# A change to a kernel

A Trainium2 kernel in Tile for eight cores. Each change is traced through the code before it is run; then its result is given, and at the end why.

## The reference

~~~python
import numpy as np
import jax
import jax.numpy as jnp
def _softmax(x, axis=-1):
    return jax.nn.softmax(x, axis=axis)
def _gelu(x):
    return jax.nn.gelu(x, approximate=True)
def _silu(x):
    return jax.nn.silu(x)
def _sigmoid(x):
    return jax.nn.sigmoid(x)
def _layernorm(x, axis=-1, eps=1e-05):
    m = jnp.mean(x, axis=axis, keepdims=True)
    v = jnp.var(x, axis=axis, keepdims=True)
    return (x - m) / jnp.sqrt(v + eps)
def _scatter_add(tgt, idx, src, axis=0):
    return tgt.at[idx].add(src)
def _segment_sum(src, seg, n):
    return jax.ops.segment_sum(src, seg, n)
kernel_name = 'mk_adj_resnorm_d1_adj_r2_368dfd'
def setup_float32(seed: int=0):
    np.random.seed(seed)
    _w = jnp.asarray
    def _rec_inputs():
        import jax
        import jax.numpy as jnp
        _gk = jax.random.key(0)
        x = -0.0005963 + 1.001 * jax.random.normal(jax.random.fold_in(_gk, 1), (2048, 256), jnp.float32)
        _a = jax.random.bernoulli(jax.random.fold_in(_gk, 2), 0.0078125, (2048, 2048))
        _a = jnp.logical_or(_a, jnp.swapaxes(_a, -1, -2))
        _a = jnp.logical_or(_a, jnp.eye(2048, dtype=bool))
        _af = _a.astype(jnp.float32)
        adj = _af
        return (x, adj)
    x, adj = _rec_inputs()
    def _L0_gnn_setup():
        import jax, jax.numpy as jnp
        import numpy as np
        N = 3072
        D_IN = 256
        D_OUT = 256
        DENSITY = 0.005
        key = jax.random.key(0)
        ks = jax.random.split(key, 12)
        x = jax.random.normal(ks[0], (N, D_IN), dtype=jnp.float32)
        adj_a = (jax.random.uniform(ks[1], (N, N)) < DENSITY).astype(jnp.float32)
        adj_b = (jax.random.uniform(ks[2], (N, N)) < DENSITY).astype(jnp.float32)
        W_sa = jax.random.normal(ks[3], (D_IN, D_OUT), dtype=jnp.float32) * (1.414 / np.sqrt(D_IN + D_OUT))
        a_sa = jax.random.normal(ks[4], (1, 2 * D_OUT), dtype=jnp.float32) * (1.414 / np.sqrt(1 + 2 * D_OUT))
        stdv = 1.0 / np.sqrt(D_OUT)
        W_gcnb = jax.random.uniform(ks[5], (D_IN, D_OUT), minval=-stdv, maxval=stdv, dtype=jnp.float32)
        b_gcnb = jax.random.uniform(ks[6], (D_OUT,), minval=-stdv, maxval=stdv, dtype=jnp.float32)
        s = 1.0 / np.sqrt(2 * D_IN)
        Wa = jax.random.uniform(ks[7], (1, 2 * D_IN), minval=-s, maxval=s, dtype=jnp.float32)
        ba = jax.random.uniform(ks[8], (1,), minval=-s, maxval=s, dtype=jnp.float32)
        Wb = jax.random.uniform(ks[9], (1, 2 * D_IN), minval=-s, maxval=s, dtype=jnp.float32)
        bb = jax.random.uniform(ks[10], (1,), minval=-s, maxval=s, dtype=jnp.float32)
        return {'x': x, 'adj_a': adj_a, 'adj_b': adj_b, 'W_sa': W_sa, 'a_sa': a_sa, 'W_gcnb': W_gcnb, 'b_gcnb': b_gcnb, 'Wa': Wa, 'ba': ba, 'Wb': Wb, 'bb': bb}
    _L0_gnn_all = _L0_gnn_setup()
    _L0_gnn_in = {k: v for k, v in _L0_gnn_all.items() if k in ('W_sa', 'a_sa', 'W_gcnb', 'b_gcnb', 'Wa', 'ba', 'Wb', 'bb')}
    del _L0_gnn_all
    return {'x': x, 'adj': adj, 'L0_gnn_W_sa': _L0_gnn_in['W_sa'], 'L0_gnn_a_sa': _L0_gnn_in['a_sa'], 'L0_gnn_W_gcnb': _L0_gnn_in['W_gcnb'], 'L0_gnn_b_gcnb': _L0_gnn_in['b_gcnb'], 'L0_gnn_Wa': _L0_gnn_in['Wa'], 'L0_gnn_ba': _L0_gnn_in['ba'], 'L0_gnn_Wb': _L0_gnn_in['Wb'], 'L0_gnn_bb': _L0_gnn_in['bb']}
def reference_float32(x, adj, L0_gnn_W_sa, L0_gnn_a_sa, L0_gnn_W_gcnb, L0_gnn_b_gcnb, L0_gnn_Wa, L0_gnn_ba, L0_gnn_Wb, L0_gnn_bb):
    import jax
    import jax.numpy as jnp
    def _L0_gnn_ref(x, adj_a, adj_b, W_sa, a_sa, W_gcnb, b_gcnb, Wa, ba, Wb, bb):
        import jax, jax.numpy as jnp
        import numpy as np
        N = 3072
        D_IN = 256
        D_OUT = 256
        DENSITY = 0.005
        type_sum_a = adj_a @ x
        type_sum_b = adj_b @ x
        attn_a = jax.nn.sigmoid(jnp.concatenate([type_sum_a, x], axis=1) @ Wa.T + ba)
        attn_b = jax.nn.sigmoid(jnp.concatenate([type_sum_b, x], axis=1) @ Wb.T + bb)
        h = x @ W_sa
        Hd = h.shape[1]
        s_left = h @ a_sa[0, :Hd]
        s_right = h @ a_sa[0, Hd:]
        scores = s_left[:, None] + s_right[None, :]
        e = jnp.where(adj_a != 0, jnp.exp(-jax.nn.leaky_relu(scores, 0.01)), 0.0)
        attn = e / (jnp.sum(e, axis=1, keepdims=True) + 1e-05)
        x_a = attn @ h
        x_b = adj_b @ (x @ W_gcnb) + b_gcnb
        return jax.nn.sigmoid(attn_a * x_a + attn_b * x_b)
    x = _layernorm(x + _L0_gnn_ref(x, adj, adj, L0_gnn_W_sa, L0_gnn_a_sa, L0_gnn_W_gcnb, L0_gnn_b_gcnb, L0_gnn_Wa, L0_gnn_ba, L0_gnn_Wb, L0_gnn_bb), axis=-1)
    return x
_drawn_inputs = setup_float32
def setup_float32(seed=0):
    import zlib
    import numpy as np
    out = dict(_drawn_inputs(seed))
    spreads = {}
    factors = {'L0_gnn_a_sa': 5.401, 'L0_gnn_b_gcnb': 8.0, 'L0_gnn_Wa': 4.394}
    for name, (base, spread) in spreads.items():
        noise = np.random.default_rng([zlib.crc32(name.encode()), seed]).standard_normal(out[name].shape)
        drawn = base * np.exp(spread * noise) if base else spread * noise
        out[name] = jnp.asarray(drawn.astype(out[name].dtype))
    for name, factor in factors.items():
        out[name] = (out[name] * factor).astype(out[name].dtype)
    return out
def setup_inputs():
    return {k: jnp.asarray(v).astype(jnp.bfloat16) for k, v in setup_float32(0).items()}
def reference(**inputs):
    out = reference_float32(**{k: v.astype(jnp.float32) for k, v in inputs.items()})
    return jax.tree.map(lambda v: v.astype(jnp.bfloat16), out)
~~~

## The kernel

This version passes the check below.

~~~python
import math
import concourse.bass as bass
import concourse.tile as tile
from concourse import mybir
from concourse.libnrt import ArmIdentity
from concourse.masks import make_identity
from concourse.replica_groups import get_dma_mask_from_physical, logical_to_physical_core_id
BF = mybir.dt.bfloat16
F32 = mybir.dt.float32
ACT = mybir.ActivationFunctionType
ALU = mybir.AluOpType
AX = mybir.AxisListType
P = 128
N = 2048
D = 256
R = 256
NT = N // P
NODE = 128
NWARM = 10
def input_shard_spec():
    return {"adj": (("core_a", "core_b", "hbm"), None)}
def kernel(tc, ins, outs):
    nc = tc.nc
    x, adj = ins["x"], ins["adj"]
    W_sa, a_sa = ins["L0_gnn_W_sa"], ins["L0_gnn_a_sa"]
    W_g, b_g = ins["L0_gnn_W_gcnb"], ins["L0_gnn_b_gcnb"]
    Wa, ba, Wb, bb = (ins["L0_gnn_" + k] for k in ("Wa", "ba", "Wb", "bb"))
    out = outs[0]
    PE, V, S, G = nc.tensor, nc.vector, nc.scalar, nc.gpsimd
    def mm(o, l, r, start=False, stop=False):
        PE.matmul(o, lhsT=l, rhs=r, start=start, stop=stop, skip_group_check=True)
    with (
        tc.sbuf_pool(name="sb", bufs=1) as sb,
        tc.psum_pool(name="ps", bufs=1) as ps,
        tc.manual_schedule(),
    ):
        wsa = sb.tile([P, 2, D], BF, name="wsa")
        acol = sb.tile([P, 4], BF, name="acol")
        arow = sb.tile([1, 2 * D], BF, name="arow")
        xown = sb.tile([P, 2, D], BF, name="xown")
        x_sb = sb.tile([P, NT, D], BF, name="x_sb")
        adj_sb = sb.tile([P, 2, N], BF, name="adj_sb")
        wgx = sb.tile([P, 2, D + 2], BF, name="wgx")
        brow = sb.tile([P, 2], BF, name="brow")
        bbc = sb.tile([P, D], BF, name="bbc")
        vb = sb.tile([P, 2, D], F32, name="vb")
        half = sb.tile([P, 1], F32, name="half")
        wc = sb.tile([P, 2, 4], BF, name="wc")
        wcol = sb.tile([P, 2, 4], BF, name="wcol")
        slp = sb.tile([P, 2, 2], BF, name="slp")
        ident = sb.tile([P, P], BF, name="ident")
        ones = sb.tile([P, R], BF, name="ones")
        mhalf = sb.tile([P, 2], F32, name="mhalf")
        lneps = sb.tile([P, 1], F32, name="lneps")
        every = [sb.tile([P, 7, D], BF, name=f"every{t}") for t in range(2)]
        mine = [sb.tile([P, D], BF, name=f"mine{t}") for t in range(2)]
        st = sb.tile([P, 2, 9], F32, name="st")
        junk = sb.tile([P, 1], F32, name="junk")
        sro = sb.tile([P, 2], F32, name="sro")
        srg = sb.tile([P, 8, 2], F32, name="srg")
        dhg = [sb.tile([P, 8, D + 2], BF, name=f"dhg{t}") for t in range(2)]
        def load_x(eng, lo, hi):
            eng.dma_start(out=x_sb[:, lo:hi, :], in_=x[P * lo : P * hi, :].rearrange("(t p) d -> p t d", p=P))
        def load_adj(eng, q):
            eng.dma_start(
                out=adj_sb[:, :, 512 * q : 512 * q + 512],
                in_=adj[:, 512 * q : 512 * q + 512].rearrange("(t p) j -> p t j", t=2),
            )
        nc.sync.dma_start(out=wsa[:], in_=W_sa.rearrange("(c p) d -> p c d", p=P))
        load_adj(nc.sync, 0)
        nc.sync.dma_start(out=arow[:], in_=a_sa[:, :])
        pid = S.partition_id()
        S.dma_start(out=xown[:], in_=x[bass.ds(pid * R, R), :].rearrange("(t p) d -> p t d", t=2))
        load_x(nc.sync, 0, 4)
        load_adj(nc.sync, 1)
        load_adj(nc.sync, 2)
        load_x(nc.sync, 4, 8)
        load_x(nc.sync, 8, 12)
        V.memset(ones[:], 1.0)
        V.memset(brow[:], 0.0)
        make_identity(nc, ident[:])
        G.memset(mhalf[:], -0.5)
        G.memset(half[:], 0.5)
        G.memset(lneps[:], math.log(1e-5))
        S.activation(junk[:], lneps[:], ACT.Exp)
        for t in range(2):
            V.memset(every[t][:], 0.0)
        V.memset(st[:, :, 6:8], 0.0)
        V.memset(st[:, :, 8:9], 4e-5 * D)
        pm = ps.tile([P, 512], F32, name="pm")
        psl = ps.tile([P, 512], F32, name="psl")
        pT = ps.tile([P, 2, R], F32, name="pT")
        pz = [ps.tile([P, 512], F32, name=f"pz{t}") for t in range(2)]
        def tr_tile(dt, name):
            return ps.tile([P, 1024 if dt == BF else 512], dt, name=name, tag="tr", bufs=3)
        adjT = sb.tile([P, NT, R], BF, name="adjT")
        e1 = sb.tile([P, NT, R], BF, name="e1")
        dm = sb.tile([P, NT, R], BF, name="dm")
        e2 = sb.tile([P, NT, R], BF, name="e2")
        down = sb.tile([P, 2], F32, name="down")
        dho = [sb.tile([P, D + 2], BF, name=f"dho{t}") for t in range(2)]
        xTo = sb.tile([P, 2, R], BF, name="xTo")
        eps = sb.tile([P, 2], F32, name="eps")
        wsaT = sb.tile([P, 2, D], BF, name="wsaT")
        Tb = sb.tile([P, 2, R], BF, name="Tb")
        gate = sb.tile([P, 2, 4], F32, name="gate")
        v1 = sb.tile([P, 2, D], F32, name="v1")
        rs = sb.tile([P, 2], F32, name="rs")
        x2 = sb.tile([P, 2, D], BF, name="x2")
        mv = sb.tile([P, 2, 2], F32, name="mv")
        rstd = sb.tile([P, 2], F32, name="rstd")
        z = [sb.tile([P, D], F32, name=f"z{t}") for t in range(2)]
        th = [sb.tile([P, D], BF, name=f"th{t}") for t in range(2)]
        y = [sb.tile([P, D], BF, name=f"y{t}") for t in range(2)]
        pas = {}
        def warm(n):
            for _ in range(n):
                mm(pz[1][:, 0:R], ones[:, 0:P], ones[:], start=True, stop=True)
        def nsr(j):
            return srg[:, j // 2, j % 2 : j % 2 + 1]
        def adj_transposes(q, lo=0, hi=4, into=None):
            dst = tr_tile(BF, f"pa{q}")[:] if into is None else into
            for u in range(lo, hi):
                pas[4 * q + u] = dst
                j = 4 * q + u
                for t in range(2):
                    PE.transpose(
                        dst[:, u * R + t * P : u * R + t * P + P], adj_sb[:, t, j * P : j * P + P], ident[:]
                    )
        def adj_evac(q, copy, lo=0, hi=4):
            copy(adjT[:, 4 * q + lo : 4 * q + hi, :].rearrange("p t i -> p (t i)"), pas[4 * q + lo][:, R * lo : R * hi])
        def t_mms(q, lo=0, hi=4):
            for j in range(4 * q + lo, 4 * q + hi):
                for c in range(2):
                    mm(pT[:, c, :], x_sb[:, j, c * P : c * P + P], adjT[:, j, :],
                       start=j == 0 and c == 0, stop=j == NT - 1)
        def p_mms(t, par, qs=range(4)):
            for j in (4 * q + 2 * u + par for q in qs for u in range(2)):
                mm(pz[t][:, 0 : D + 1], e2[:, j, t * P : t * P + P], dhg[par][:, j // 2, 0 : D + 1],
                   start=j == 0, stop=j == NT - 1)
        def exps(par, qs):
            for j in (4 * q + 2 * u + par for q in qs for u in range(2)):
                S.activation(e1[:, j, :], psl[:, 0:R], ACT.Exp, bias=nsr(j))
        def masks(q):
            js = slice(4 * q, 4 * q + 4)
            V.tensor_scalar(dm[:, js, :], adjT[:, js, :], 0.0, None, op0=ALU.not_equal)
        def mins(par, q):
            w = (slice(None), slice(4 * q + par, 4 * q + 4, 2), slice(None))
            V.tensor_tensor(e2[w], e1[w], dm[w], op=ALU.min)
        def own_rows(t):
            S.activation(dho[t][:, 0:D], pz[1][:, t * D : t * D + D], ACT.Copy, scale=down[:, t : t + 1])
            G.tensor_copy(dho[t][:, D : D + 2], down[:, t : t + 1].to_broadcast([P, 2]))
        def spread(t):
            return cc.remote_dma_broadcast_einops(
                dhg[t][:], dho[t][:], remote_sem=cc.sems[1 + t], repeat="R p f -> S p R f"
            )
        with tc.collective(replica_groups=[list(range(8))], shared_outs=[srg[:], dhg[0][:], dhg[1][:]], sems=3) as cc:
            for o, src in enumerate((ba, bb)):
                G.dma_start(out=brow[0:1, o : o + 1], in_=src.rearrange("(o d) -> o d", o=1))
            warm(NWARM)
            ptw = tr_tile(BF, "ptw")
            for dc in range(2):
                for kc in range(2):
                    PE.transpose(
                        ptw[:, dc * D + kc * P : dc * D + kc * P + P], wsa[:, kc, dc * P : dc * P + P], ident[:]
                    )
            V.tensor_copy(wsaT[:].rearrange("p a b -> p (a b)"), ptw[:, 0:512])
            adj_transposes(0, 0, 2)
            pac = pm[:, 8:12]
            for c in range(4):
                mm(pac[:, c : c + 1], arow[:, P * c : P * c + P], ones[0:1, 0:1], start=c == 0, stop=True)
            V.tensor_copy(acol[:], pac)
            adj_evac(0, S.copy, 0, 2)
            pxo = [tr_tile(BF, "pxo"), pz[0][:].bitcast(BF)]
            for kc in range(2):
                for t in range(2):
                    PE.transpose(pxo[kc][:, t * P : t * P + P], xown[:, t, kc * P : kc * P + P], ident[:])
            pw = pm[:, 16:20].rearrange("p (k s) -> p k s", k=2)
            for kc in range(2):
                for dc in range(2):
                    mm(pw[:, kc, :], wsaT[:, dc, kc * P : kc * P + P],
                       acol[:].rearrange("p (s c) -> p c s", s=2)[:, dc, :],
                       start=kc == 0 and dc == 0, stop=dc == 1)
            V.tensor_copy(xTo[:, 0, :], pxo[0][:, 0:R])
            V.tensor_scalar(wcol[:, :, 0:2], pw, -0.99, None, op0=ALU.mult)
            V.tensor_copy(xTo[:, 1, :], pxo[1][:, 0:R])
            V.scalar_tensor_tensor(
                wcol[:, :, 2:4], in0=pw, scalar=-0.99, in1=wcol[:, :, 0:2], op0=ALU.mult, op1=ALU.subtract
            )
            adj_transposes(0, 2, 4, into=tr_tile(BF, "pa0b")[:])
            adj_evac(0, S.copy, 2, 4)
            t_mms(0, 0, 1)
            psc = pm[:, 32:36].rearrange("p (t s) -> p t s", t=2)
            for t in range(2):
                for k, (kc, v) in enumerate(((0, 0), (1, 0), (0, 2), (1, 2))):
                    mm(psc[:, t, :], xTo[:, kc, t * P : t * P + P], wcol[:, kc, v : v + 2],
                       start=t == 0 and k == 0, stop=k == 3)
            V.tensor_copy(sro[:], psc[:, :, 1])
            V.memset(adj_sb[:, 0, 1536:1537], 0.0)
            t_mms(0, 1, 2)
            inc = cc.remote_dma_broadcast_einops(srg[:], sro[:], remote_sem=cc.sems[0], repeat="R p f -> S p R f")
            load_adj(nc.sync, 3)
            load_x(nc.sync, 12, 16)
            with nc.allow_non_contiguous_dma(reason="small columns"):
                for g, w in enumerate((Wa, Wb)):
                    nc.sync.dma_start(out=wc[:, g, :], in_=w.rearrange("o (c p) -> p (o c)", p=P))
            nc.sync.dma_start(out=wgx[:, :, 0:D], in_=W_g.rearrange("(c p) d -> p c d", p=P))
            nc.sync.dma_start(out=bbc[:], in_=b_g.rearrange("(o d) -> o d", o=1).to_broadcast([P, D]))
            V.tensor_copy(slp[:, :, 0], psc[:, :, 0])
            V.tensor_tensor(slp[:, :, 1], psc[:, :, 0], slp[:, :, 0], op=ALU.subtract)
            S.activation(down[:], psc[:, :, 1], ACT.Exp, scale=0.01 / 0.99)
            for t in range(2):
                for kc in range(2):
                    mm(pz[1][:, t * D : t * D + D], xTo[:, kc, t * P : t * P + P], wsa[:, kc, :],
                       start=t == 0 and kc == 0, stop=kc == 1)
            own_rows(0)
            incs = [inc, spread(0)]
            adj_transposes(1)
            adj_evac(1, V.tensor_copy)
            for t in range(2):
                for v in range(2):
                    mm(psl[:, t * P : t * P + P], slp[:, t, v : v + 1].to_broadcast([P, P]), ident[:],
                       start=t == 0 and v == 0, stop=v == 1)
            S.activation(eps[:], psc[:, :, 0], ACT.Exp, bias=lneps[:], scale=-0.01 / 0.99)
            own_rows(1)
            incs.append(spread(1))
            for sem, n, buf in zip(cc.sems, incs, (srg, dhg[0], dhg[1])):
                cc.wait_inc(sem, n, acquire=[buf[:]])
        with tc.collective(replica_groups=[list(range(8))], shared_outs=[every[0][:], every[1][:]], sems=4) as cc:
            adj_transposes(2)
            adj_evac(2, V.tensor_copy)
            t_mms(0, 2, 4)
            exps(0, range(4))
            t_mms(1)
            adj_transposes(3)
            t_mms(2)
            G.tensor_copy(wgx[:, :, D : D + 2], wc[:, :, 0:2].rearrange("p g c -> p c g"))
            masks(0)
            masks(1)
            mins(0, 0)
            mins(0, 1)
            masks(2)
            adj_evac(3, V.tensor_copy)
            t_mms(3)
            mins(0, 2)
            masks(3)
            mins(0, 3)
            exps(1, range(4))
            for q in range(4):
                mins(1, q)
                if q == 2:
                    V.tensor_copy(Tb[:].rearrange("p a b -> p (a b)"), pT[:].rearrange("p a b -> p (a b)"))
            V.tensor_scalar(x2[:], xown[:], 2.0, None, op0=ALU.mult)
            pv = [tr_tile(F32, f"pv{t}") for t in range(2)]
            def value_mms(t):
                ts = slice(t * P, t * P + P)
                mm(pv[t][:, D : D + 2], ones[:, 0:P], brow[:], start=True)
                for c in range(2):
                    mm(pv[t][:, D : D + 2], xTo[:, c, ts], wc[:, :, 2 + c])
                for c in range(2):
                    mm(pv[t][:, 0 : D + 2], Tb[:, c, ts], wgx[:, c, :], stop=c == 1)
            def gates(t):
                S.activation(gate[:, t, 0:2], pv[t][:, D : D + 2], ACT.Tanh, scale=0.5)
            def value_bias(t):
                V.tensor_tensor(vb[:, t, :], pv[t][:, 0:D], bbc[:], op=ALU.add)
            def value_gate(t):
                S.activation(gate[:, t, 0:2], gate[:, t, 0:2], ACT.Identity, bias=half[:], scale=0.5)
            def value_scale(t):
                S.activation(v1[:, t, :], vb[:, t, :], ACT.Copy, scale=gate[:, t, 1:2])
            p_mms(0, 0)
            value_mms(0)
            value_mms(1)
            p_mms(0, 1)
            p_mms(1, 0)
            p_mms(1, 1)
            def rs_add(t):
                V.tensor_add(rs[:, t : t + 1], pz[t][:, D : D + 1], eps[:, t : t + 1])
            def rs_inv(t):
                V.reciprocal(rs[:, t : t + 1], rs[:, t : t + 1])
            def rs_gate(t):
                V.tensor_mul(rs[:, t : t + 1], rs[:, t : t + 1], gate[:, t, 0:1])
            def gated(t):
                V.scalar_tensor_tensor(
                    z[t][:], in0=pz[t][:, 0:D], scalar=rs[:, t : t + 1], in1=v1[:, t, :], op0=ALU.mult, op1=ALU.add
                )
                S.activation(th[t][:], z[t][:], ACT.Tanh, scale=0.5)
            def norm_y(t):
                V.tensor_tensor(y[t][:], th[t][:], x2[:, t, :], op=ALU.add)
            def norm_rstd(t):
                V.bn_aggr(mv[:, t, :], st[:, t, :])
                if t == 0:
                    G.tensor_tensor(rstd[:, 0:1], mv[:, 0, 1:2], mhalf[:, 0:1], op=ALU.pow)
                else:
                    S.activation(rstd[:, 1:2], mv[:, 1, 1:2], ACT.Abs_reciprocal_sqrt)
            def norm_out(t):
                V.tensor_scalar(
                    mine[t][:], y[t][:], mv[:, t, 0:1], rstd[:, t : t + 1], op0=ALU.subtract, op1=ALU.mult
                )
            def send(t):
                for arm in tc.SwitchCoreId([mybir.EngineType.Pool], n=NODE):
                    rank = arm.logical % 8
                    base = arm.logical - rank
                    if rank == 0:
                        if t == 0:
                            cc.wait_entry_barrier(synchronizes=[every[0][:], every[1][:]])
                        incs = 0
                        for r in range(1, 8):
                            m = get_dma_mask_from_physical(logical_to_physical_core_id(base + r), arm.pa.phys)
                            incs += m.bit_count()
                        cc.wait_inc(cc.sems[t], incs, acquire=[every[t][:]])
                    else:
                        dst = ArmIdentity(logical_to_physical_core_id(base), n=NODE)
                        m = get_dma_mask_from_physical(arm.pa.phys, dst.pa.phys)
                        cc.remote_dma(
                            every[t][:, rank - 1, :], mine[t][:], remote_sem=cc.sems[t], local_sem=cc.sems[2 + t],
                            pid=dst.pa.pnc, routing_id=dst.pa.rid, dma_engine_mask=m,
                        )
            def sends_done():
                for arm in tc.SwitchCoreId([mybir.EngineType.Pool], n=NODE):
                    rank = arm.logical % 8
                    if rank:
                        dst = logical_to_physical_core_id(arm.logical - rank)
                        m = get_dma_mask_from_physical(arm.pa.phys, dst)
                        for t in range(2):
                            cc.wait_inc(cc.sems[2 + t], m.bit_count(), acquire_for_writing=[mine[t][:]])
            for t in range(2):
                gates(t)
                value_gate(t)
                value_bias(t)
                value_scale(t)
            rs_add(0)
            rs_inv(0)
            rs_gate(0)
            gated(0)
            norm_y(0)
            V.bn_stats(st[:, 0, 0:6], y[0][:])
            norm_rstd(0)
            norm_out(0)
            send(0)
            rs_add(1)
            rs_inv(1)
            rs_gate(1)
            gated(1)
            norm_y(1)
            V.bn_stats(st[:, 1, 0:6], y[1][:])
            norm_rstd(1)
            norm_out(1)
            send(1)
            sent = G.memset(junk[:], 0.0)
            sends_done()
        oview = out.rearrange("(r t p) d -> t p r d", t=2, p=P)
        for t in range(2):
            nc.sync.dma_start(out=oview[t, :, 0, :], in_=mine[t][:])
        stores = [nc.sync.dma_start(out=oview[t, :, 1:8, :], in_=every[t][:]) for t in range(2)]
        tc.add_manual_dep(stores[0].ins, sent.ins.name,
            mybir.DependencyInfo(mybir.DependencyClass.Sync, mybir.DependencyReason.DATA), reason="sends first")
~~~

## The check

Each version is built for the chip and then run in the instruction-level simulator with its race detector on. The run must end, and the outputs must be finite and agree with the reference within bounds. A version can fail by a data race, a semaphore race, a deadlock, NaN or inf, wrong values, a read of memory that it has not written, or a refusal by the build. The simulator fills memory that was never written with NaN and refuses most reads of bytes that still belong to an earlier tile. Tile gives a tile its slot at its first write; tiles of one tag take their slots in the order in which the code first writes them, while other ready work may be reordered; a deadlock over slots is found when the kernel is built. The race detector takes semaphore waits and drains, with what follows from them, as order. Queue order serves between TensorE's matmuls and transposes, except in the row-tile case below; on another engine it does not order a compute instruction's write after an earlier compute instruction's read, whatever the distance. It also counts as data races, when nothing orders them, two engines on one PSUM bank and 32-partition quadrant, reads included; two matmuls from different row tiles of one tiling mode into one bank and quadrant; and two Pool instructions in which different Q7 cores both read or both write the same 16 partitions, the cores being counted from each operand's start partition. A wait on an engine's compute instruction covers its earlier compute instructions. Most reads of SBUF or PSUM bytes last written under another tensor's name are refused, padding included.

## Change 1, to the kernel above

~~~diff
--- before.py
+++ after.py
@@ -106,6 +106,7 @@
         gate = sb.tile([P, 2, 4], F32, name="gate")
         v1 = sb.tile([P, 2, D], F32, name="v1")
         rs = sb.tile([P, 2], F32, name="rs")
+        iga = sb.tile([P, 2], F32, name="iga")
         x2 = sb.tile([P, 2, D], BF, name="x2")
         mv = sb.tile([P, 2, 2], F32, name="mv")
         rstd = sb.tile([P, 2], F32, name="rstd")
@@ -241,14 +242,15 @@
             mins(0, 1)
             masks(2)
             adj_evac(3, V.tensor_copy)
+            mins(0, 2)
+            p_mms(0, 0, (0,))
             t_mms(3)
-            mins(0, 2)
             masks(3)
             mins(0, 3)
             exps(1, range(4))
             for q in range(4):
                 mins(1, q)
-                if q == 2:
+                if q == 0:
                     V.tensor_copy(Tb[:].rearrange("p a b -> p (a b)"), pT[:].rearrange("p a b -> p (a b)"))
             V.tensor_scalar(x2[:], xown[:], 2.0, None, op0=ALU.mult)
             pv = [tr_tile(F32, f"pv{t}") for t in range(2)]
@@ -267,21 +269,20 @@
                 S.activation(gate[:, t, 0:2], gate[:, t, 0:2], ACT.Identity, bias=half[:], scale=0.5)
             def value_scale(t):
                 S.activation(v1[:, t, :], vb[:, t, :], ACT.Copy, scale=gate[:, t, 1:2])
-            p_mms(0, 0)
+            p_mms(0, 0, range(1, 4))
             value_mms(0)
             value_mms(1)
             p_mms(0, 1)
             p_mms(1, 0)
             p_mms(1, 1)
-            def rs_add(t):
-                V.tensor_add(rs[:, t : t + 1], pz[t][:, D : D + 1], eps[:, t : t + 1])
-            def rs_inv(t):
-                V.reciprocal(rs[:, t : t + 1], rs[:, t : t + 1])
-            def rs_gate(t):
-                V.tensor_mul(rs[:, t : t + 1], rs[:, t : t + 1], gate[:, t, 0:1])
+            def row_scale(t):
+                V.scalar_tensor_tensor(
+                    rs[:, t : t + 1], in0=pz[t][:, D : D + 1], scalar=eps[:, t : t + 1], in1=iga[:, t : t + 1],
+                    op0=ALU.add, op1=ALU.mult,
+                )
             def gated(t):
                 V.scalar_tensor_tensor(
-                    z[t][:], in0=pz[t][:, 0:D], scalar=rs[:, t : t + 1], in1=v1[:, t, :], op0=ALU.mult, op1=ALU.add
+                    z[t][:], in0=pz[t][:, 0:D], scalar=rs[:, t : t + 1], in1=v1[:, t, :], op0=ALU.divide, op1=ALU.add
                 )
                 S.activation(th[t][:], z[t][:], ACT.Tanh, scale=0.5)
             def norm_y(t):
@@ -327,20 +328,18 @@
                 gates(t)
                 value_gate(t)
                 value_bias(t)
+            for t in range(2):
+                V.reciprocal(iga[:, t : t + 1], gate[:, t, 0:1])
                 value_scale(t)
-            rs_add(0)
-            rs_inv(0)
-            rs_gate(0)
+            row_scale(0)
             gated(0)
             norm_y(0)
             V.bn_stats(st[:, 0, 0:6], y[0][:])
             norm_rstd(0)
+            row_scale(1)
+            gated(1)
             norm_out(0)
             send(0)
-            rs_add(1)
-            rs_inv(1)
-            rs_gate(1)
-            gated(1)
             norm_y(1)
             V.bn_stats(st[:, 1, 0:6], y[1][:])
             norm_rstd(1)
~~~

### Trace

1. Hunks in the diff's order.
   - `iga`, a new SBUF tile [128, 2] F32, 8 bytes a partition.
   - `mins(0, 2)` is now written ahead of the PE work, and `p_mms(0, 0, (0,))` is issued before `t_mms(3)`. This touches `pz[0]`, `e2` and `dhg[0]`. The `Tb` copy moves from q == 2 to q == 0 (`pT`, `Tb`).
   - `p_mms(0, 0)` becomes `p_mms(0, 0, range(1, 4))`. `rs_add`, `rs_inv` and `rs_gate` become one `row_scale`. `gated` divides by `rs` instead of multiplying.
   - `V.reciprocal(iga, gate[:, t, 0:1])` is added before each `value_scale`.
   - `row_scale(1)` and `gated(1)` move ahead of `norm_out(0)` and `send(0)`.

2. The split accumulation in `pz[0]`. For par 0 and q = 0, j runs over 0 and 2, with `start=j == 0` only at j = 0. The later call covers q = 1..3: j = 4, 6, 8, 10, 12, 14, none of them a start. `p_mms(0, 1)` adds j = 1, 3, ..., 15, with stop at 15. Each j occurs once. Does anything clear the bank's bits between the two parts? `t_mms(3)` writes `pT`, whose [P, 2, 256] F32 fills its own 2 KiB bank; `value_mms` writes `pv`, in the "tr" slots; `warm` writes only `pz[1]`, and earlier. A start clears bits in its own bank only, as the Trainium skill's PSUM page has it. The sum survives the split.

3. Are the inputs of the early part ready? `e2[:, 0]` and `e2[:, 2]` come from `mins(0, 0)` (w = 0:4:2), written before the matmuls. `dhg[0]` is acquired by `cc.wait_inc(sem, n, acquire=[buf[:]])` in the first collective. The earlier user of the `pz[0]` bank is `pxo[1]`, a bitcast view of the same tile, read by `V.tensor_copy(xTo[:, 1, :], pxo[1][:, 0:R])`; it is tracked under the same tile, so the new start follows that read.

4. Could PE and VectorE wait on each other? PE: `t_mms(2)`, then j = 0 and 2, which wait on `mins(0, 0)`, then `t_mms(3)`, which waits on `adj_evac(3)`. VectorE: masks 0 and 1, mins(0, 0), mins(0, 1), masks 2, adj_evac(3), mins(0, 2), masks 3, and so on. `adj_evac(3)` needs `adj_transposes(3)`, which PE issues before the early matmuls. `mins(0, 0)` needs `exps(0, ...)` on ScalarE, which depends on `psl` and `srg`. There is no cycle.

5. The `Tb` copy at q == 0. It reads `pT`, whose last writer `t_mms(3)` is already written in the code, so it takes a wait on it. VectorE then stalls until the `pT` sums end, and PE's `t_mms(3)` waits on nothing later on VectorE. `pT` is complete at j = 15. The readers of `Tb`, the `value_mms`, come later. Tag order stays pa3, pv0, pv1, so slots are as before.

6. Operands of `row_scale`: in0 is `pz[t][:, 256:257]` in PSUM; the scalar `eps` and in1 `iga` are SBUF F32, all from partition 0. One tensor input is from PSUM, which the Trainium skill's PSUM page allows. `gated` has in0 in PSUM, `rs` as scalar and `v1` in SBUF, the same shape of operands, with `divide`. `iga` column t is written by its reciprocal before `row_scale(t)`.

7. The algebra. Before: z = pz * gate/(sum + eps) + v1. Now rs = (sum + eps) * (1/gate) and z = pz / rs + v1. These are equal for a nonzero gate. Can the gate be zero? It comes from `ACT.Tanh, scale=0.5` and then `ACT.Identity, bias=half[:], scale=0.5`, that is 0.5 * tanh(s/2) + 0.5 in F32. When tanh rounds to -1, the result is exactly 0.

8. The size of s. `Wa` is uniform within 1/sqrt(512) = 0.0442, times 4.394 gives 0.194, a standard deviation of 0.112. One row x dotted with half of `Wa` has deviation 0.112 * 16 = 1.79. A row of adj has about 0.0156 * 2048 + 1 = 33 ones, so the neighbour sum has 1.79 * 5.7 = 10.3. With x's own half, s has about 10.4. tanh(s/2) rounds to -1 where 2e^s falls below about 3e-8, so s under about -18, or 1.7 deviations. That is some 4 % of 2048 rows, near 90 in all and about 11 a core.

9. What those rows do. `V.reciprocal(iga[:, t : t + 1], gate[:, t, 0:1])` takes 1/0 and stores inf in `iga`. `row_scale` gives (positive) * inf = inf in `rs`. `gated` then gives pz/inf = 0, so z = v1, finite and even right. The former code kept the zero in a product (`rs_gate` multiplied a finite reciprocal by 0) and had no inf. So inf appears in two intermediate tiles, although the output would be finite. The check names NaN or inf as a failure; whether an intermediate one counts depends on its watching instruction values, which the printed lines do not show.

10. The remaining order changes. `gated(1)` before `norm_out(0)`: `z`, `th` and `y` are separate per t, and `rs`, `mv`, `rstd` and `gate` use separate columns. `norm_out(0)` waits on the G `pow` for `rstd[:, 0:1]`; nothing in tile 1's work depends on `send(0)`. `send(0)` still follows `norm_out(0)`, and `send(1)` follows `norm_out(1)`, so the sends, counts and `sends_done` are unchanged. `value_scale` reads gate column 1 while the reciprocal reads column 0; both are reads. `value_bias` and `gates` still read `pv` in distinct calls that Tile orders by bank.

11. Weighing. Order, slots and operands hold. The one real change of numeric range is the reciprocal of a gate that underflows to exact zero, certain for dozens of rows with these inputs, independent of schedule. The forecast is inf on the way, in `iga` and then `rs`; the doubt is that division by inf turns it back into a correct finite z, which passes if only outputs are examined.

Verdict before the run: it produces NaN or inf (chance of passing: 32 in 100).

### Result

The version produced NaN or inf.

~~~text
concourse.bass_interp.WorkerFailure: Worker process crashed during simulation: 1 (exit code 1), 2 (exit code 1), 3 (exit code 1), 4 (exit code 1), 5 (exit code 1), 6 (exit code 1), 7 (exit code 1), 8 (exit code 1)
Worker 1 raised bass_rust.NonfiniteError: iga_174 has 10 nonfinite elements, 7.8125%
(The other workers' errors are in this exception's `raised`, and on stderr.)
~~~

## Trying a fix

Step 9 found it. The message's `iga_174` is `iga`; its 10 nonfinite elements, 7.8125 % of 128, match one written column on worker 1. The repair can keep `gate` above zero; `half`, read only by `value_gate`, supplies that without another instruction.

~~~diff
--- before.py
+++ after.py
@@ -81,5 +81,5 @@
         make_identity(nc, ident[:])
         G.memset(mhalf[:], -0.5)
-        G.memset(half[:], 0.5)
+        G.memset(half[:], 0.5 + 2.0 ** -20)
         G.memset(lneps[:], math.log(1e-5))
         S.activation(junk[:], lneps[:], ACT.Exp)
~~~

With tanh at -1 the gate becomes 2^-20, exact in F32, so `iga` is at most about 1e6 and `rs` stays finite. Both gates shift by under 1e-6, far below bfloat16 resolution of the output. No instruction, count or space changes. The remaining risk is a tanh result further below -1 than the margin, or a fault in the reordered matmuls, or in `divide`, that the first failure hid. Chance of passing: 88 in 100.

The patched version stopped with an error in the simulator.

~~~text
concourse.bass_interp.WorkerFailure: Worker process crashed during simulation: 1 (exit code 1), 2 (exit code 1), 3 (exit code 1), 5 (exit code 1), 6 (exit code 1), 7 (exit code 1)
Worker 1 raised NotImplementedError: DVE TensorScalarPtr wait:S[Activation_88]>=28 out=[dt.float32@z0_178_set:[[256, 128], [1, 256]]] in=[dt.float32@pz0_158_set:[[512, 128], [1, 256]], dt.float32@rs_173_set:[[2, 128], [1, 1]], dt.float32@v1_172_set:[[512, 128], [1, 256]]] op0=AluOpType.divide reverse0=False op1=AluOpType.add reverse1=False apply_transpose=False is_tensor_scalar_addr=False is_scalar_tensor_tensor=True is_tensor_tensor_scan=False negate_second_output=False  update:S[DVE_88]++1 layer=timed_kernel: divide has no VectorE implementation on trn2 (neuron-cc rejects it); use GpSimd
(The other workers' errors are in this exception's `raised`, and on stderr.)
~~~

### A second try, on top of the first

The first fault is gone: worker 1 passes the reciprocals into `iga` and the `row_scale`, and stops at a second fault that the inf had hidden. The message shows the instruction of `gated(0)`, with `pz0_158` in PSUM, `rs_173` as scalar and `v1_172`: its `op0=ALU.divide`, set by the change, has no VectorE implementation on trn2. GpSimd, which the message suggests, cannot read PSUM, where `pz[0]` lies, as the Trainium skill's PSUM page states. The repair must supply the quotient through a multiply by the inverse of `rs`. Inverting the one column inside `row_scale` does so for both tiles, while `iga` and the fused add and multiply stay: two instructions on the chain instead of the former three. No other printed line uses `ALU.divide`.

~~~diff
--- before.py
+++ after.py
@@ -281,7 +281,8 @@
                     op0=ALU.add, op1=ALU.mult,
                 )
+                V.reciprocal(rs[:, t : t + 1], rs[:, t : t + 1])
             def gated(t):
                 V.scalar_tensor_tensor(
-                    z[t][:], in0=pz[t][:, 0:D], scalar=rs[:, t : t + 1], in1=v1[:, t, :], op0=ALU.divide, op1=ALU.add
+                    z[t][:], in0=pz[t][:, 0:D], scalar=rs[:, t : t + 1], in1=v1[:, t, :], op0=ALU.mult, op1=ALU.add
                 )
                 S.activation(th[t][:], z[t][:], ACT.Tanh, scale=0.5)
~~~

`gated` is again the multiply and add of the passing kernel, and the in-place reciprocal is the one that `rs_inv` used. `rs` before it is a positive sum times a finite `iga` of at least about 1, so its inverse is finite and equals gate over sum. Tile orders the added instruction by its accesses to `rs`. The risk left is a fault after `gated`, in the reordered tail or the sends, which no run has reached. Chance of passing: 90 in 100.

The patched version passed the check.

The patched version passes the check. The offset cures the inf, and the restored multiply with its reciprocal cures the missing `divide`; it was not run on a chip. The run supports the reordered tail, the early `p_mms` and the `Tb` copy together, but none alone. It gives up the direct division, puts one reciprocal back on each tile's chain, and raises both gate columns by 2^-20, the second one needlessly. The only order added is that of the new reciprocal, after the write of `rs` and before `gated` reads it.

## Why change 1 failed

Two rules decide the case. The first is the check's own, shown by the first message: a nonfinite value in an intermediate tile can end the run. The second comes from the second message: `divide` has no VectorE implementation on trn2, and neuron-cc rejects it.

Before the change, `rs_inv` inverted only the row sum and `rs_gate` multiplied by the gate, so a zero gate gave a plain 0; `gated` multiplied by `rs`.

On a chip the inf by itself would do no harm as far as the printed code shows. With `rs` inverted and multiplied, an inf in it would become 0 and z would be `v1`, the right value. The division as the change wrote it has no VectorE form to run there. Neither was run on a chip.

The trace in hindsight. For the inf, the decision fell in steps 7 to 9: the zero gate, its frequency, and the inf stored in `iga`. Recounted: 0.0442 · 4.394 is 0.194, deviation 0.112, times 16 is 1.79, times 5.74, the root of 33, is 10.3. "about 11 a core" is an estimate over 256 rows, or 5 to 6 in a column of 128; the message shows about twice that, the same order of magnitude. The result settles the doubt of steps 9 and 11: an intermediate inf counts.

Step 6 compared only the shape of the operands and let `divide` through, and step 11's "operands hold" left the operation unexamined; step 9's pz/inf rests on the same division. The second run refuted that. Step 4's absence of a cycle and the orders of steps 5 and 10 are kept by the patched version, which passed.

To carry over. When a multiplication by a gate is rewritten as a division by its reciprocal, check whether the gate can round to exactly zero for the test's inputs, since the inf fails this check even if a later division would cancel it; and check that the engine implements the division at all.
